# Reordering the steady-state step across PE, ScalarE, VectorE and GpSimd, with mixing, moments, mask-making and counting deferred one step

A Trainium2 kernel in raw Bass, reviewed for correctness before it was run.

## The reference

~~~python
import numpy as np
import jax
import jax.numpy as jnp
def _softmax(x, axis=-1):
    return jax.nn.softmax(x, axis=axis)
def _gelu(x):
    return jax.nn.gelu(x, approximate=True)
def _silu(x):
    return jax.nn.silu(x)
def _sigmoid(x):
    return jax.nn.sigmoid(x)
def _layernorm(x, axis=-1, eps=1e-05):
    m = jnp.mean(x, axis=axis, keepdims=True)
    v = jnp.var(x, axis=axis, keepdims=True)
    return (x - m) / jnp.sqrt(v + eps)
def _scatter_add(tgt, idx, src, axis=0):
    return tgt.at[idx].add(src)
def _segment_sum(src, seg, n):
    return jax.ops.segment_sum(src, seg, n)
kernel_name = 'mk_adj_seq_d1_adj_r2_39fcec'
def setup_inputs(seed: int=0):
    np.random.seed(seed)
    _w = jnp.asarray
    def _rec_inputs():
        import jax
        import jax.numpy as jnp
        _gk = jax.random.key(seed)
        x = 0.0003765 + 1 * jax.random.normal(jax.random.fold_in(_gk, 1), (64, 128, 256), jnp.float32)
        _w = (1.0 + jnp.arange(128, dtype=jnp.float32)) ** (-0.5)
        _w = _w / _w.mean()
        _pij = jnp.clip(0.0625 * _w[:, None] * _w[None, :], 0.0, 1.0)
        _a = jax.random.uniform(jax.random.fold_in(_gk, 2), (64, 128, 128)) < _pij
        adj = _a.astype(jnp.int32)
        return (x, adj)
    x, adj = _rec_inputs()
    def _L0_gnn_setup():
        import jax, jax.numpy as jnp
        import numpy as np
        B, N, H, D = (8, 512, 256, 4)
        EPS = 1e-08
        LN_EPS = 1e-05
        def _linear(x, W, b):
            return x @ W.T + b
        key = jax.random.key(seed)
        ks = jax.random.split(key, 20)
        inp = {'adj': jax.random.randint(ks[0], (B, N, N), 0, D + 1, dtype=jnp.int32), 'relative_pos': jax.random.randint(ks[1], (B, N, N), 0, 16, dtype=jnp.int32), 'hid': jax.random.normal(ks[2], (B, N, H), dtype=jnp.float32), 'Wd': jax.random.normal(ks[3], (H, D * H), dtype=jnp.float32) * (1.0 / np.sqrt(D * H)), 'bd': jnp.zeros((H,), jnp.float32)}
        s = 1.0 / np.sqrt(H)
        for i, nm in enumerate(['ri', 'rh', 'zi', 'zh', 'ni', 'nh']):
            inp['W' + nm] = jax.random.normal(ks[4 + i], (H, H), dtype=jnp.float32) * s
            inp['b' + nm] = jnp.zeros((H,), jnp.float32)
        inp['gamma'] = jnp.ones((H,), jnp.float32)
        inp['beta'] = jnp.zeros((H,), jnp.float32)
        return inp
    _L0_gnn_all = _L0_gnn_setup()
    _L0_gnn_in = {k: v for k, v in _L0_gnn_all.items() if k in ('Wd', 'bd', 'Wri', 'bri', 'Wrh', 'brh', 'Wzi', 'bzi', 'Wzh', 'bzh', 'Wni', 'bni', 'Wnh', 'bnh', 'gamma', 'beta')}
    del _L0_gnn_all
    return {'x': x, 'adj': adj, 'L0_gnn_Wd': _L0_gnn_in['Wd'], 'L0_gnn_bd': _L0_gnn_in['bd'], 'L0_gnn_Wri': _L0_gnn_in['Wri'], 'L0_gnn_bri': _L0_gnn_in['bri'], 'L0_gnn_Wrh': _L0_gnn_in['Wrh'], 'L0_gnn_brh': _L0_gnn_in['brh'], 'L0_gnn_Wzi': _L0_gnn_in['Wzi'], 'L0_gnn_bzi': _L0_gnn_in['bzi'], 'L0_gnn_Wzh': _L0_gnn_in['Wzh'], 'L0_gnn_bzh': _L0_gnn_in['bzh'], 'L0_gnn_Wni': _L0_gnn_in['Wni'], 'L0_gnn_bni': _L0_gnn_in['bni'], 'L0_gnn_Wnh': _L0_gnn_in['Wnh'], 'L0_gnn_bnh': _L0_gnn_in['bnh'], 'L0_gnn_gamma': _L0_gnn_in['gamma'], 'L0_gnn_beta': _L0_gnn_in['beta']}
def reference(x, adj, L0_gnn_Wd, L0_gnn_bd, L0_gnn_Wri, L0_gnn_bri, L0_gnn_Wrh, L0_gnn_brh, L0_gnn_Wzi, L0_gnn_bzi, L0_gnn_Wzh, L0_gnn_bzh, L0_gnn_Wni, L0_gnn_bni, L0_gnn_Wnh, L0_gnn_bnh, L0_gnn_gamma, L0_gnn_beta):
    import jax
    import jax.numpy as jnp
    def _L0_gnn_ref(adj, relative_pos, hid, Wd, bd, Wri, bri, Wrh, brh, Wzi, bzi, Wzh, bzh, Wni, bni, Wnh, bnh, gamma, beta):
        import jax, jax.numpy as jnp
        import numpy as np
        B, N, H, D = (8, 512, 256, 4)
        EPS = 1e-08
        LN_EPS = 1e-05
        def _linear(x, W, b):
            return x @ W.T + b
        dt = hid.dtype
        labels = jnp.arange(1, D + 1, dtype=adj.dtype)
        mask = (adj[None] == labels[:, None, None, None]).astype(dt)
        weight = mask / (jnp.sum(mask, axis=-1, keepdims=True) + EPS)
        agg = jnp.einsum('dbmn,bnh->bmdh', weight, hid).reshape(hid.shape[0], hid.shape[1], D * H)
        out = jax.nn.relu(_linear(agg, Wd, bd))
        r = jax.nn.sigmoid(_linear(out, Wri, bri) + _linear(hid, Wrh, brh))
        z = jax.nn.sigmoid(_linear(out, Wzi, bzi) + _linear(hid, Wzh, bzh))
        n = jnp.tanh(_linear(out, Wni, bni) + r * _linear(hid, Wnh, bnh))
        out = (1.0 - z) * n + z * hid
        mu = jnp.mean(out, axis=-1, keepdims=True)
        var = jnp.var(out, axis=-1, keepdims=True)
        return (out - mu) / jnp.sqrt(var + LN_EPS) * gamma + beta
    x = _L0_gnn_ref(adj, adj, x, L0_gnn_Wd, L0_gnn_bd, L0_gnn_Wri, L0_gnn_bri, L0_gnn_Wrh, L0_gnn_brh, L0_gnn_Wzi, L0_gnn_bzi, L0_gnn_Wzh, L0_gnn_bzh, L0_gnn_Wni, L0_gnn_bni, L0_gnn_Wnh, L0_gnn_bnh, L0_gnn_gamma, L0_gnn_beta)
    return x
_drawn_inputs = setup_inputs
def setup_inputs(seed=0):
    import zlib
    import numpy as np
    out = dict(_drawn_inputs(seed))
    spreads = {'L0_gnn_bd': (0.0, 0.1),
     'L0_gnn_bri': (0.0, 0.66),
     'L0_gnn_brh': (0.0, 0.615),
     'L0_gnn_bzi': (0.0, 0.1),
     'L0_gnn_bzh': (0.0, 0.1),
     'L0_gnn_bni': (0.0, 0.1),
     'L0_gnn_bnh': (0.0, 0.1),
     'L0_gnn_gamma': (1.0, 0.2),
     'L0_gnn_beta': (0.0, 0.1)}
    factors = {'L0_gnn_Wri': 2.797}
    for name, (base, spread) in spreads.items():
        noise = np.random.default_rng([zlib.crc32(name.encode()), seed]).standard_normal(out[name].shape)
        drawn = base * np.exp(spread * noise) if base else spread * noise
        out[name] = jnp.asarray(drawn.astype(out[name].dtype))
    for name, factor in factors.items():
        out[name] = (out[name] * factor).astype(out[name].dtype)
    return out
~~~

## The kernel before

This version passed the check below.

Parts that the change does not touch are left out, as marked.

~~~python
import concourse.bass as bass
from concourse import mybir
from contextlib import ExitStack
GRAPHS, N, H, D = 64, 128, 256, 4
EPS, LN_EPS = 1e-8, 1e-5
HC = H // 128
PAIRS = GRAPHS // 2
LAG_GATES = 2
LAG_MIX = LAG_GATES + 1
LAG_NORM = LAG_MIX + 1
STEPS = PAIRS + LAG_NORM
XRING = 4
BODY = XRING
HEAD = 2
YS = 4
YPAIRS = PAIRS - YS
FIRST = 6
ROUNDS = 6
LAST = FIRST + ROUNDS * BODY
ODD, EVEN = 1, 0
GATE = 3 * 128
A21, A22, A11, A12, S1, S3, S2, S4 = range(8)
B11, B21, B22, T1, T2, T3, T4, B12 = range(8)
WBLOCKS = 8
PLAIN = 3
ASKED = (B11, B21, B12, B22, T1, T2, T3, T4)
PLAIN_BLOCKS = ASKED[:4]
SUMS = ASKED[4:]
def gnn_kernel(nc, x, xT, adjT, wdT, wgT, bd, vectors, out):
    f32, f32r, bf16, i32 = mybir.dt.float32, mybir.dt.float32r, mybir.dt.bfloat16, mybir.dt.int32
    ALU, ACT = mybir.AluOpType, mybir.ActivationFunctionType
    ctx = ExitStack()
    with ctx:
        def sb(name, shape, dt=f32):
            return ctx.enter_context(nc.sbuf_tensor(name, shape, dt))
        def bank(name):
            return ctx.enter_context(nc.psum_tensor(name, [128, 512], f32))
        def sem(name):
            return ctx.enter_context(nc.semaphore(name))
# ... lines 40 to 346 left out
        def _(pe):
# ... lines 348 to 451 left out
            def step(i, up):
# ... lines 453 to 552 left out
                if has_pair(q):
                    pe.wait_ge(u3_ready, up(q))
                    product(alpha, A22, T4).then_inc(p4_done, 1)
                    pe.wait_ge(c22_ready, up(q + 1))
                    product(gamma, S4, B22).then_inc(p3_done, 1)
                if has_pair(i):
                    p_part(i, 1, False)
                if has_pair(i + 1):
                    count(i + 1)
            def fast_step(i, up):
                q, n, slot = i - LAG_GATES, i - YS + 1, i % XRING
                def y_product(dst, left, w, first=False):
                    return three_passes(dst[:, :], x_hi[:, slot, left, :], x_lo[:, slot, left, :], *wd_block(w), first=first)
                def product(dst, left, w):
                    three_passes(dst[:, 0:GATE], x_hi[:, q % XRING, left, :], x_lo[:, q % XRING, left, :],
                                 wx_hi[:, w, :], wx_lo[:, w, :])
# ... lines 569 to 571 left out
                if n == 1:
                    pe.wait_ge(ylo_ready[0], 2 * YS)
                else:
                    pe.wait_ge(yl21_ready, up(n - 1))
                y_product(y_alpha, A11, B11, True).then_inc(yp1_done, 1)
                pe.wait_ge(alpha_loaded, up(q + 1))
                pe.wait_ge(olo_ready, up(q + 1))
                product(alpha, A11, B11).then_inc(p1_done, 1)
                pe.wait_ge(p_scaled, up(4 * i, 4))
                p_products(i - 1, 1, True)
                pe.wait_ge(y11_seeded, up(n))
                if n == 1:
                    pe.wait_ge(wdt_ready, 3)
                y_product(y_alpha, S2, T2).then_inc(yp6_done, 1)
                y_product(beta, A12, B21).then_inc(yp2_done, 1)
                pe.wait_ge(out_ready, up(2 * i, 2))
                pe.wait_ge(counts_ready, up(i + 1))
                transposes()
                pe.wait_ge(gamma_loaded, up(q + 1))
                pe.wait_ge(oslo_ready, up(q))
                product(gamma, S1, T1).then_inc(p5_done, 1)
                pe.wait_ge(u2y_ready, up(n))
                y_product(y_alpha, S3, T3).then_inc(yp7_done, 1)
                if n == 1:
                    pe.wait_ge(ylo_ready[1], 2 * YS)
                else:
                    pe.wait_ge(y12_ready, up(n - 1))
                y_product(y_gamma, S1, T1, True).then_inc(yp5_done, 1)
                pe.wait_ge(beta_seeded, up(q + 1))
                product(alpha, S2, T2).then_inc(p6_done, 1)
                product(beta, A12, B21).then_inc(p2_done, 1)
                pe.wait_ge(u3y_ready, up(n))
                if n == 1:
                    pe.wait_ge(wdt_ready, 4)
                y_product(y_alpha, A22, T4).then_inc(yp4_done, 1)
                pe.wait_ge(u2_ready, up(q))
                product(alpha, S3, T3).then_inc(p7_done, 1)
                pe.wait_ge(y22_ready, up(n))
                y_product(y_gamma, S4, B22).then_inc(yp3_done, 1)
                pe.wait_ge(yl21_ready, up(n))
                pe.wait_ge(yl22_ready, up(n))
                pe.wait_ge(out_ready, up(2 * i, 2))
                p_products(i, 0, False)
                pe.wait_ge(u3_ready, up(q))
                product(alpha, A22, T4).then_inc(p4_done, 1)
                pe.wait_ge(p_scaled, up(4 * i + 2, 4))
                p_products(i, 0, True)
                pe.wait_ge(c22_ready, up(q + 1))
                product(gamma, S4, B22).then_inc(p3_done, 1)
                if has_pair(i + 1):
                    pe.wait_ge(masks_ready, up(D * (i + 2), D))
                    pe.wait_ge(olo_ready, up(i))
                    counted(i + 1)
                pe.wait_ge(yl11_ready, up(n))
                pe.wait_ge(yl12_ready, up(n))
                pe.wait_ge(out_ready, up(2 * i + 1, 2))
                p_products(i, 1, False)
            def tail():
                q, last, slot = PAIRS - 2, PAIRS - 1, (PAIRS - 1) % XRING
                def product(dst, left, w):
                    three_passes(dst[:, 0:GATE], x_hi[:, q % XRING, left, :], x_lo[:, q % XRING, left, :],
                                 wx_hi[:, w, :], wx_lo[:, w, :])
# ... lines 634 to 640 left out
                pe.wait_ge(alpha_loaded, PAIRS - 1)
                pe.wait_ge(olo_ready, PAIRS - 1)
                product(alpha, A11, B11).then_inc(p1_done, 1)
                pe.wait_ge(p_scaled, 4 * PAIRS)
                p_products(last, 1, True)
                pe.wait_ge(gamma_loaded, PAIRS - 1)
                pe.wait_ge(oslo_ready, PAIRS - 2)
                product(gamma, S1, T1).then_inc(p5_done, 1)
                pe.wait_ge(beta_seeded, PAIRS - 1)
                product(alpha, S2, T2).then_inc(p6_done, 1)
                pe.wait_ge(out_ready, 2 * PAIRS)
                transposes()
# ... lines 653 to 675 left out
        def _(act):
# ... lines 677 to 748 left out
            def step(i, up):
# ... lines 750 to 841 left out
                if has_pair(i - 1):
# ... lines 843 to 845 left out
                    nc.scalar.activation(o_hi[:, (i - 1) % 2, 3:7, :], o_sums[:, 1:5, :], ACT.Copy)\
                        .then_inc(oshi_ready, 1)
                y_high(1, 1)
                if i == HEAD:
# ... lines 850 to 854 left out
                    act.wait_ge(p3_done, 1)
                    nc.scalar.activation(c_sb[:, ODD, 1, :], mix[:, :], ACT.Copy).then_inc(c12_ready, 1)
                if has_pair(q):
                    act.wait_ge(p4_done, up(q + 1))
                    if q >= 1:
                        act.wait_ge(pre_ready, up(q))
                        act.wait_ge(rz_ready, up(q))
                    nc.scalar.activation(c_sb[:, 0, 0, :], alpha[:, :], ACT.Copy).then_inc(c21_ready, 1)
                act.wait_ge(c21_ready, up(i - 1))
                nc.scalar.activation(alpha[:, :], vec_rows[:, 0:512], ACT.Copy).then_inc(alpha_loaded, 1)
            def fast_step(i, up):
                q, m, n = i - LAG_GATES, i - LAG_MIX, i - YS + 1
                def scale(k, g):
                    act.wait_ge(p_first, up(2 * k + g + 1, 2))
                    act.wait_ge(ratio_ready, up(k + 1))
                    for b in range(2):
                        nc.scalar.activation(p_bank[:, b * H:(b + 1) * H], p_bank[:, b * H:(b + 1) * H], ACT.Copy,
                                             scale=ratio[:, k % 2, g, b:b + 1]).then_inc(p_scaled, 1)
                scale(i - 1, 1)
                if has_pair(i + 1):
                    k = i + 1
                    act.wait_ge(xsum_ready, up(3 * k, 3))
                    act.wait_ge(p3_done, up(i - 2))
                    nc.scalar.activation(x_hi[:, k % XRING, :, :], x_f[:, k % 2, :, :], ACT.Copy).then_inc(xhi_ready, 1)
                act.wait_ge(yp1_done, up(n))
                act.wait_ge(c11_ready, up(q))
                nc.scalar.activation(beta[:, :], y_alpha[:, :], ACT.Copy).then_inc(y11_seeded, 1)
                act.wait_ge(c12_ready, up(q))
                nc.scalar.activation(gamma[:, :], bias_step[:, :], ACT.Copy).then_inc(gamma_loaded, 1)
                if n == 1:
                    act.wait_ge(wdt_sum, 4)
                    act.wait_ge(y_done[1], 2 * YS)
                    nc.scalar.activation(wd_block(T4)[0], wd_sum_of[T4], ACT.Copy).then_inc(wdt_hi_ready, 1)
                act.wait_ge(c21_ready, up(m + 1))
                act.wait_ge(c22_ready, up(m + 1))
                act.wait_ge(zpart_ready, up(m))
                act.wait_ge(rn_ready, up(m))
                nc.scalar.activation(rz_sb[:, :, :, :], c_sb[:, :, :, 128:GATE], ACT.Sigmoid).then_inc(rz_ready, 1)
                act.wait_ge(yp6_done, up(n))
                if n >= 2:
                    act.wait_ge(yl12_ready, up(n - 1))
                nc.scalar.activation(u2_y[:, :], y_alpha[:, :], ACT.Copy).then_inc(u2y_ready, 1)
                act.wait_ge(yp2_done, up(n))
                nc.scalar.activation(y_hi[:, ODD, half(0)], beta[:, :], ACT.Copy).then_inc(yh11_ready, 1)
                act.wait_ge(t_done, up(i))
                act.wait_ge(p3_done, up(i - 2))
                nc.scalar.activation(o_hi[:, (i - 1) % 2, 0:3, :],
                                     t_bank[:, N:4 * N].rearrange("p (b n) -> p b n", b=3), ACT.Relu).then_inc(ohi_ready, 1)
                act.wait_ge(osum_ready, up(4 * (i - 1), 4))
                nc.scalar.activation(o_sums[:, A21, :], t_bank[:, 0:N], ACT.Relu).then_inc(relu_ready, 1)
                act.wait_ge(pre_ready, up(m + 1))
                act.wait_ge(mix_ready, up(m))
                nc.scalar.activation(n_sb[:, :], pre_n[:, :], ACT.Tanh).then_inc(tanh_ready, 1)
                act.wait_ge(p1_done, up(q + 1))
                act.wait_ge(yl11_ready, up(n))
                nc.scalar.activation(beta[:, :], alpha[:, :], ACT.Copy).then_inc(beta_seeded, 1)
                act.wait_ge(yp7_done, up(n))
                if n >= 2:
                    act.wait_ge(yl22_ready, up(n - 1))
                nc.scalar.activation(u3_y[:, :], y_alpha[:, :], ACT.Copy).then_inc(u3y_ready, 1)
                act.wait_ge(osum_ready, up(4 * i, 4))
                nc.scalar.activation(o_hi[:, (i - 1) % 2, 3:7, :], o_sums[:, 1:5, :], ACT.Copy).then_inc(oshi_ready, 1)
                act.wait_ge(y22_ready, up(n))
                nc.scalar.activation(y_hi[:, EVEN, half(1)], u3_y[:, :], ACT.Copy).then_inc(yh22_ready, 1)
                act.wait_ge(p6_done, up(q + 1))
                act.wait_ge(c12_ready, up(q))
                nc.scalar.activation(u2_sb[:, :], alpha[:, :], ACT.Copy).then_inc(u2_ready, 1)
                act.wait_ge(p2_done, up(q + 1))
                act.wait_ge(pre_ready, up(q))
                act.wait_ge(rz_ready, up(q))
                nc.scalar.activation(c_sb[:, ODD, 0, :], beta[:, :], ACT.Copy).then_inc(c11_ready, 1)
                act.wait_ge(yp4_done, up(n))
                nc.scalar.activation(y_hi[:, EVEN, half(0)], y_alpha[:, :], ACT.Copy).then_inc(yh21_ready, 1)
                act.wait_ge(p7_done, up(q + 1))
                act.wait_ge(c22_ready, up(q))
                nc.scalar.activation(u3_sb[:, :], alpha[:, :], ACT.Copy).then_inc(u3_ready, 1)
                scale(i, 0)
                act.wait_ge(y12_ready, up(n))
                nc.scalar.activation(y_hi[:, ODD, half(1)], u2_y[:, :], ACT.Copy).then_inc(yh12_ready, 1)
                act.wait_ge(p4_done, up(q + 1))
                nc.scalar.activation(c_sb[:, EVEN, 0, :], alpha[:, :], ACT.Copy).then_inc(c21_ready, 1)
                act.wait_ge(c21_ready, up(i - 1))
                nc.scalar.activation(alpha[:, :], vec_rows[:, 0:512], ACT.Copy).then_inc(alpha_loaded, 1)
            def tail():
# ... lines 939 to 941 left out
                def sigmoid(k):
                    for ready in (c11_ready, c21_ready, c22_ready, c12_ready):
                        act.wait_ge(ready, k + 1)
                    act.wait_ge(zpart_ready, k)
                    act.wait_ge(rn_ready, k)
                    nc.scalar.activation(rz_sb[:, :, :, :], c_sb[:, :, :, 128:GATE], ACT.Sigmoid).then_inc(rz_ready, 1)
                def tanh(k):
                    act.wait_ge(pre_ready, k + 1)
                    act.wait_ge(mix_ready, k)
                    nc.scalar.activation(n_sb[:, :], pre_n[:, :], ACT.Tanh).then_inc(tanh_ready, 1)
                def evict(g, src, done, signal):
                    act.wait_ge(done, last)
                    act.wait_ge(pre_ready, last - 1)
                    act.wait_ge(rz_ready, last - 1)
                    nc.scalar.activation(c_sb[:, g, 0, :], src[:, :], ACT.Copy).then_inc(signal, 1)
# ... lines 957 to 1029 left out
        def _(dve):
# ... lines 1031 to 1116 left out
            def step(i, up):
# ... lines 1118 to 1262 left out
                if q >= 1:
                    dve.wait_ge(p3_done, up(q + 1))
                    dve.wait_ge(u2_ready, up(q))
                    if q >= 1:
                        dve.wait_ge(pre_ready, up(q))
                        dve.wait_ge(rz_ready, up(q))
                    nc.vector.tensor_tensor(c_sb[:, 1, 1, :], gamma[:, :], u2_sb[:, :], ALU.add).then_inc(c12_ready, 1)
            def fast_step(i, up):
                q, m, j, n = i - LAG_GATES, i - LAG_MIX, i - LAG_NORM, i - YS + 1
                def sum_labels(k, g):
                    dve.wait_ge(p_done, up(2 * k + g + 1, 2))
                    dve.wait_ge(t_done, up(k))
                    nc.vector.scalar_tensor_tensor(out_rows[:, g, :], p_bank[:, 0:H], rcount[:, k % 2, g, 1:2],
                                                   bd_rows[:, :], ALU.mult, ALU.add).then_inc(half_ready, 1)
                    dve.wait_ge(half_ready, up(2 * k + g + 1, 2))
                    nc.vector.scalar_tensor_tensor(out_rows[:, g, :], p_bank[:, H:2 * H], rcount[:, k % 2, g, 3:4],
                                                   out_rows[:, g, :], ALU.mult, ALU.add).then_inc(out_ready, 1)
                def norm_centre(g):
                    dve.wait_ge(mv_ready, up(2 * j + 2, 2))
                    nc.vector.scalar_tensor_tensor(mix[:, g * H:(g + 1) * H], mix[:, g * H:(g + 1) * H],
                                                   mean_var[:, g, 0:1], vec_rows[:, gamma_rows],
                                                   ALU.subtract, ALU.mult).then_inc(scaled_ready, 1)
                dve.wait_ge(count_done, up(i + 1))
                dve.wait_ge(half_ready, up(2 * i - 2, 2))
                nc.vector.tensor_scalar(counts[:, i % 2, :, :], t_bank[:, 0:2 * D].rearrange("p (g d) -> p g d", g=2),
                                        EPS, None, ALU.add).then_inc(counts_ready, 1)
                norm_centre(0)
                dve.wait_ge(counts_ready, up(i + 1))
                dve.wait_ge(out_ready, up(2 * i - 2, 2))
                nc.vector.reciprocal(rcount[:, i % 2, :, :], counts[:, i % 2, :, :]).then_inc(rcount_ready, 1)
                norm_centre(1)
                dve.wait_ge(rcount_ready, up(i + 1))
                nc.vector.tensor_tensor(ratio[:, i % 2, :, :], rcount[:, i % 2, :, 0:4:2],
                                        counts[:, i % 2, :, 1:4:2], ALU.mult).then_inc(ratio_ready, 1)
                dve.wait_ge(rstd_ready, up(j + 1))
                if j >= 2:
                    dve.wait_ge(stored[j % 2], up(16 * (j // 2), 8))
                for g in range(2):
                    dve.wait_ge(scaled_ready, up(2 * j + g + 1, 2))
                    nc.vector.scalar_tensor_tensor(normed[:, j % 2, g, :], mix[:, g * H:(g + 1) * H],
                                                   rstd[:, g:g + 1], vec_rows[:, beta_rows],
                                                   ALU.mult, ALU.add).then_inc(result_ready, 1)
                sum_labels(i - 1, 1)
                if n == 1:
                    dve.wait_ge(wdt_hi_ready, 4)
                    hi, lo = wd_block(T4)
                    nc.vector.tensor_tensor(*split_lo(lo, wd_sum_of[T4], hi)).then_inc(wdt_ready, 1)
                dve.wait_ge(rz_ready, up(m + 1))
                dve.wait_ge(pre_ready, up(m))
                dve.wait_ge(result_ready, up(2 * m, 2))
                nc.vector.tensor_tensor(mix[:, :].rearrange("p (g j f) -> p g j f", g=2, j=2), c_sb[:, :, :, 0:128],
                                        rz_sb[:, :, 0, :].rearrange("p g (j f) -> p g j f", j=2), ALU.mult)\
                    .then_inc(rn_ready, 1)
                dve.wait_ge(rn_ready, up(m + 1))
                dve.wait_ge(tanh_ready, up(m))
                nc.vector.tensor_tensor(pre_n[:, :].rearrange("p (g j f) -> p g j f", g=2, j=2),
                                        mix[:, :].rearrange("p (g j f) -> p g j f", g=2, j=2),
                                        c_sb[:, :, :, GATE:512], ALU.add).then_inc(pre_ready, 1)
                dve.wait_ge(yh11_ready, up(n))
                nc.vector.tensor_tensor(*split_lo(y_lo[:, ODD, half(0)], beta[:, :], y_hi[:, ODD, half(0)]))\
                    .then_inc(yl11_ready, 1)
                blocks = t_bank[:, :].rearrange("p (b n) -> p b n", b=4)
                dve.wait_ge(relu_ready, up(i))
                dve.wait_ge(oslo_ready, up(i - 2))
                nc.vector.scalar_tensor_tensor(o_sums[:, S1 - 3, :], blocks[:, A22, :], 0.0, o_sums[:, A21, :],
                                               ALU.max, ALU.add).then_inc(osum_ready, 1)
                nc.vector.scalar_tensor_tensor(o_sums[:, S3 - 3, :], blocks[:, A11, :], 0.0, o_sums[:, A21, :],
                                               ALU.max, ALU.subtract).then_inc(osum_ready, 1)
                dve.wait_ge(osum_ready, up(4 * i - 2, 4))
                nc.vector.scalar_tensor_tensor(o_sums[:, S2 - 3, :], blocks[:, A11, :], 0.0, o_sums[:, S1 - 3, :],
                                               ALU.max, ALU.subtract).then_inc(osum_ready, 1)
                dve.wait_ge(ohi_ready, up(i))
                nc.vector.scalar_tensor_tensor(o_lo[:, (i - 1) % 2, 0:3, :], blocks[:, 1:4, :], 0.0,
                                               o_hi[:, (i - 1) % 2, 0:3, :].bitcast(f32),
                                               ALU.max, ALU.subtract).then_inc(olo_ready, 1)
                dve.wait_ge(osum_ready, up(4 * i - 1, 4))
                nc.vector.scalar_tensor_tensor(o_sums[:, S4 - 3, :], blocks[:, A12, :], 0.0, o_sums[:, S2 - 3, :],
                                               ALU.max, ALU.add).then_inc(osum_ready, 1)
                dve.wait_ge(yp5_done, up(n))
                dve.wait_ge(u3y_ready, up(n))
                nc.vector.tensor_tensor(u3_y[:, :], y_gamma[:, :], u3_y[:, :], ALU.add).then_inc(y22_ready, 1)
                dve.wait_ge(zpart_ready, up(m + 1))
                dve.wait_ge(pre_ready, up(m + 1))
                nc.vector.tensor_tensor(mix[:, :], z_part[:, :], n_sb[:, :], ALU.add).then_inc(mix_ready, 1)
                dve.wait_ge(mix_ready, up(m + 1))
                dve.wait_ge(mv_ready, up(2 * m, 2))
                for g in range(2):
                    nc.vector.bn_stats(stats[:, g, :], mix[:, g * H:(g + 1) * H]).then_inc(stats_ready[g], 1)
                dve.wait_ge(yh21_ready, up(n))
                nc.vector.tensor_tensor(*split_lo(y_lo[:, EVEN, half(0)], y_alpha[:, :], y_hi[:, EVEN, half(0)]))\
                    .then_inc(yl21_ready, 1)
                for g in range(2):
                    dve.wait_ge(vec_loaded, 32)
                    dve.wait_ge(stats_ready[g], up(m + 1))
                    nc.vector.bn_aggr(mean_var[:, g, :], stats[:, g, :]).then_inc(mv_ready, 1)
                dve.wait_ge(p5_done, up(q + 1))
                dve.wait_ge(u3_ready, up(q))
                dve.wait_ge(pre_ready, up(q))
                dve.wait_ge(rz_ready, up(q))
                nc.vector.tensor_tensor(c_sb[:, EVEN, 1, :], gamma[:, :], u3_sb[:, :], ALU.add).then_inc(c22_ready, 1)
                dve.wait_ge(yp3_done, up(n))
                dve.wait_ge(u2y_ready, up(n))
                nc.vector.tensor_tensor(u2_y[:, :], y_gamma[:, :], u2_y[:, :], ALU.add).then_inc(y12_ready, 1)
                if has_pair(i + 1):
                    dve.wait_ge(p_done, up(2 * i, 2))
                    make_masks(i + 1, up(16 * ((i + 1) // 2 + 1), 8))
                sum_labels(i, 0)
                dve.wait_ge(p3_done, up(q + 1))
                dve.wait_ge(u2_ready, up(q))
                nc.vector.tensor_tensor(c_sb[:, ODD, 1, :], gamma[:, :], u2_sb[:, :], ALU.add).then_inc(c12_ready, 1)
            def tail():
                last = PAIRS - 1
                def centre(k, g):
                    dve.wait_ge(mv_ready, 2 * k + 2)
                    nc.vector.scalar_tensor_tensor(mix[:, g * H:(g + 1) * H], mix[:, g * H:(g + 1) * H],
                                                   mean_var[:, g, 0:1], vec_rows[:, gamma_rows],
                                                   ALU.subtract, ALU.mult).then_inc(scaled_ready, 1)
                def normal(k):
                    dve.wait_ge(rstd_ready, k + 1)
                    dve.wait_ge(stored[k % 2], 16 * (k // 2))
                    for g in range(2):
                        dve.wait_ge(scaled_ready, 2 * k + g + 1)
                        nc.vector.scalar_tensor_tensor(normed[:, k % 2, g, :], mix[:, g * H:(g + 1) * H],
                                                       rstd[:, g:g + 1], vec_rows[:, beta_rows],
                                                       ALU.mult, ALU.add).then_inc(result_ready, 1)
                def hidden(k, place):
                    if k == last - 1:
                        dve.wait_ge(late_r_ready, 1)
                    else:
                        dve.wait_ge(rz_ready, k + 1)
                    dve.wait_ge(pre_ready, k)
                    four = lambda t: t.rearrange("p (g j f) -> p g j f", g=2, j=2)
                    nc.vector.tensor_tensor(four(place[:, :]), c_sb[:, :, :, 0:128],
# ... lines 1396 to 1434 left out
                def end_stats_of(g, n):
                    dve.wait_ge(end_mix_ready, n)
                    nc.vector.bn_stats(end_stats[:, g, :], end_mix[g]).then_inc(end_stats_ready, 1)
                def end_mean(g, n):
                    dve.wait_ge(end_stats_ready, n)
                    nc.vector.bn_aggr(end_mv[:, g, :], end_stats[:, g, :]).then_inc(end_mv_ready, 1)
                def end_centre(g, n):
                    dve.wait_ge(end_mv_ready, n)
                    nc.vector.scalar_tensor_tensor(end_mix[g], end_mix[g], end_mv[:, g, 0:1],
                                                   vec_rows[:, gamma_rows], ALU.subtract, ALU.mult).then_inc(end_centred, 1)
                def end_normal(g, n):
                    dve.wait_ge(end_centred, n)
                    dve.wait_ge(end_rstd_ready, n)
                    nc.vector.scalar_tensor_tensor(end_out[:, g, :], end_mix[g], end_rstd[:, g:g + 1],
                                                   vec_rows[:, beta_rows], ALU.mult, ALU.add).then_inc(end_ready[g], 1)
                centre(last - 3, 0)
                centre(last - 3, 1)
                dve.wait_ge(p_done, 2 * PAIRS)
                dve.wait_ge(t_done, last)
                nc.vector.scalar_tensor_tensor(out_rows[:, 1, :], p_bank[:, 0:H], rcount[:, last % 2, 1, 1:2],
                                               bd_rows[:, :], ALU.mult, ALU.add).then_inc(half_ready, 1)
                dve.wait_ge(half_ready, 2 * PAIRS)
                nc.vector.scalar_tensor_tensor(out_rows[:, 1, :], p_bank[:, H:2 * H], rcount[:, last % 2, 1, 3:4],
                                               out_rows[:, 1, :], ALU.mult, ALU.add).then_inc(out_ready, 1)
                dve.wait_ge(y12_ready, YPAIRS)
                hidden(last - 2, y_bank[1])
                normal(last - 3)
# ... lines 1462 to 1465 left out
                nc.vector.tensor_tensor(*split_lo(o_lo[:, last % 2, 3, :], blocks[:, 0, :], o_hi[:, last % 2, 3, :]))\
                    .then_inc(olo_ready, 1)
                dve.wait_ge(p5_done, last)
                dve.wait_ge(u3_ready, last - 1)
                dve.wait_ge(rz_ready, last - 1)
                nc.vector.tensor_tensor(c_sb[:, EVEN, 1, :], gamma[:, :], u3_sb[:, :], ALU.add).then_inc(c22_ready, 1)
                dve.wait_ge(result_ready, 2 * (last - 2))
                mixed(last - 2)
                dve.wait_ge(p3_done, last)
                dve.wait_ge(u2_ready, last - 1)
                nc.vector.tensor_tensor(c_sb[:, ODD, 1, :], gamma[:, :], u2_sb[:, :], ALU.add).then_inc(c12_ready, 1)
                moments(last - 2)
                dve.wait_ge(c12_ready, last)
# ... lines 1479 to 1512 left out
        def _(pool):
# ... lines 1514 to 1566 left out
            def step(i, up):
# ... lines 1568 to 1591 left out
                if has_pair(m):
# ... lines 1593 to 1599 left out
                    if m >= 1:
                        pool.wait_ge(mix_ready, up(m))
                    nc.gpsimd.tensor_tensor(z_part[:, :].rearrange("p (g f) -> p g f", g=2), rz_sb[:, :, 1, :],
                                            from_n[:, :].rearrange("p (g f) -> p g f", g=2), ALU.mult)\
                        .then_inc(zpart_ready, 1)
                if i == HEAD:
                    weights_o(T1)
                    weights_o(T2)
                if has_pair(i - 1):
                    pool.wait_ge(oshi_ready, up(i))
                    if i >= 4:
                        pool.wait_ge(p3_done, up(i - 2))
                    nc.gpsimd.tensor_tensor(*split_lo(o_lo[:, (i - 1) % 2, 3:7, :], o_sums[:, 1:5, :],
                                                      o_hi[:, (i - 1) % 2, 3:7, :])).then_inc(oslo_ready, 1)
                if i == HEAD:
                    weights_o(T3)
                    weights_o(T4)
                if has_pair(m):
                    pool.wait_ge(mv_ready, up(2 * m + 2, 2))
                    nc.gpsimd.tensor_tensor(var_eps[:, :], mean_var[:, :, 1], ln_eps[:, :], ALU.add)\
                        .then_inc(ve_ready, 1)
                    if m >= 1:
                        pool.wait_ge(result_ready, up(2 * m, 2))
                    pool.wait_ge(ve_ready, up(m + 1))
                    nc.gpsimd.tensor_tensor(rstd[:, :], var_eps[:, :], power[:, :], ALU.pow).then_inc(rstd_ready, 1)
            def fast_step(i, up):
                m, n = i - LAG_MIX, i - YS + 1
                if n == 1:
                    sum_blocks(i + 1, up, 16 * ((i + 1) // 2 + 1))
                if has_pair(i + 1):
                    k = i + 1
                    pool.wait_ge(xhi_ready, up(k - 1))
                    nc.gpsimd.tensor_tensor(*split_lo(x_lo[:, k % XRING, :, :], x_f[:, k % 2, :, :],
                                                      x_hi[:, k % XRING, :, :])).then_inc(xlo_ready, 1)
                if has_pair(i + 2):
                    sum_blocks(i + 2, up, up(16 * ((i + 2) // 2 + 1), 8))
                pool.wait_ge(tanh_ready, up(m + 1))
                pool.wait_ge(rows_loaded[m % 2], up(16 * (m // 2 + 1), 8))
                pool.wait_ge(zpart_ready, up(m))
                nc.gpsimd.tensor_tensor(from_n[:, :], x_rows[:, m % 2, :, :].rearrange("p g f -> p (g f)"), n_sb[:, :],
                                        ALU.subtract).then_inc(from_ready, 1)
                pool.wait_ge(from_ready, up(m + 1))
                pool.wait_ge(mix_ready, up(m))
                nc.gpsimd.tensor_tensor(z_part[:, :].rearrange("p (g f) -> p g f", g=2), rz_sb[:, :, 1, :],
                                        from_n[:, :].rearrange("p (g f) -> p g f", g=2), ALU.mult).then_inc(zpart_ready, 1)
                pool.wait_ge(yh22_ready, up(n))
                nc.gpsimd.tensor_tensor(*split_lo(y_lo[:, EVEN, half(1)], u3_y[:, :], y_hi[:, EVEN, half(1)]))\
                    .then_inc(yl22_ready, 1)
                pool.wait_ge(oshi_ready, up(i))
                pool.wait_ge(p3_done, up(i - 2))
                nc.gpsimd.tensor_tensor(*split_lo(o_lo[:, (i - 1) % 2, 3:7, :], o_sums[:, 1:5, :],
                                                  o_hi[:, (i - 1) % 2, 3:7, :])).then_inc(oslo_ready, 1)
                pool.wait_ge(mv_ready, up(2 * m + 2, 2))
                nc.gpsimd.tensor_tensor(var_eps[:, :], mean_var[:, :, 1], ln_eps[:, :], ALU.add).then_inc(ve_ready, 1)
                pool.wait_ge(result_ready, up(2 * m, 2))
                pool.wait_ge(ve_ready, up(m + 1))
                nc.gpsimd.tensor_tensor(rstd[:, :], var_eps[:, :], power[:, :], ALU.pow).then_inc(rstd_ready, 1)
                pool.wait_ge(yh12_ready, up(n))
                nc.gpsimd.tensor_tensor(*split_lo(y_lo[:, ODD, half(1)], u2_y[:, :], y_hi[:, ODD, half(1)]))\
                    .then_inc(yl12_ready, 1)
            def tail():
                last = PAIRS - 1
                def mixing(m):
                    pool.wait_ge(tanh_ready, m + 1)
                    pool.wait_ge(rows_loaded[m % 2], 16 * (m // 2 + 1))
                    pool.wait_ge(zpart_ready, m)
                    nc.gpsimd.tensor_tensor(from_n[:, :], x_rows[:, m % 2, :, :].rearrange("p g f -> p (g f)"), n_sb[:, :],
                                            ALU.subtract).then_inc(from_ready, 1)
                    pool.wait_ge(from_ready, m + 1)
                    pool.wait_ge(mix_ready, m)
                    nc.gpsimd.tensor_tensor(z_part[:, :].rearrange("p (g f) -> p g f", g=2), rz_sb[:, :, 1, :],
                                            from_n[:, :].rearrange("p (g f) -> p g f", g=2), ALU.mult)\
                        .then_inc(zpart_ready, 1)
                def root(m):
                    pool.wait_ge(mv_ready, 2 * m + 2)
                    nc.gpsimd.tensor_tensor(var_eps[:, :], mean_var[:, :, 1], ln_eps[:, :], ALU.add).then_inc(ve_ready, 1)
                    pool.wait_ge(ve_ready, m + 1)
                    nc.gpsimd.tensor_tensor(rstd[:, :], var_eps[:, :], power[:, :], ALU.pow).then_inc(rstd_ready, 1)
                def end_root(g, n):
                    pool.wait_ge(end_mv_ready, n)
                    nc.gpsimd.tensor_tensor(end_ve[:, g:g + 1], end_mv[:, g, 1:2], ln_eps[:, 0:1], ALU.add)                        .then_inc(end_ve_ready, 1)
                    pool.wait_ge(end_ve_ready, n)
                    nc.gpsimd.tensor_tensor(end_rstd[:, g:g + 1], end_ve[:, g:g + 1], power[:, 0:1], ALU.pow)                        .then_inc(end_rstd_ready, 1)
                def add_beta(m, n):
                    pool.wait_ge(late_scaled, 2 * n)
                    nc.gpsimd.tensor_tensor(normed[:, m % 2, :, :], normed[:, m % 2, :, :],
                                            vec_rows[:, beta_rows].unsqueeze(1).broadcast_to([128, 2, H]), ALU.add)\
                        .then_inc(late_ready, 1)
                mixing(last - 2)
                pool.wait_ge(result_ready, 2 * (last - 2))
                root(last - 2)
                mixing(last - 1)
                pool.wait_ge(mix_ready, last)
                add_beta(last - 2, 1)
                root(last - 1)
# ... lines 1695 to 1700 left out
def kernel(x, adj, L0_gnn_Wd, L0_gnn_bd, L0_gnn_Wri, L0_gnn_bri, L0_gnn_Wrh, L0_gnn_brh, L0_gnn_Wzi, L0_gnn_bzi,
# ... lines 1702 to 1730 left out
    args = [nc.dram_tensor(f"in_{n}", a.shape, mybir.dt.from_np(a.dtype), kind="ExternalInput").ap()
            for n, a in arrays.items()]
    args.append(nc.dram_tensor("out", (PAIRS, N, 2 * H), mybir.dt.float32, kind="ExternalOutput").ap())
# ... lines 1734 to 1737 left out
~~~

## The change

The steady-state step is rescheduled so that each engine reaches the work others wait for sooner. Mixing, layer-norm moments and the reciprocal root for pair `m` move out of step `i` to the front of the next step, where the pair is called `j`. Masks and label counts for pair `i` are likewise made in step `i` rather than step `i - 1`. Evictions and splits that feed PE are pulled ahead of less urgent work, and the tail gains the stages that the last fast step no longer performs.

~~~diff
--- before.py
+++ after.py
@@ -576,21 +576,25 @@
                 y_product(y_alpha, A11, B11, True).then_inc(yp1_done, 1)
                 pe.wait_ge(alpha_loaded, up(q + 1))
                 pe.wait_ge(olo_ready, up(q + 1))
                 product(alpha, A11, B11).then_inc(p1_done, 1)
+                if n >= 2:
+                    pe.wait_ge(masks_ready, up(D * (i + 1), D))
+                    pe.wait_ge(olo_ready, up(i - 1))
+                    counted(i)
                 pe.wait_ge(p_scaled, up(4 * i, 4))
                 p_products(i - 1, 1, True)
                 pe.wait_ge(y11_seeded, up(n))
                 if n == 1:
                     pe.wait_ge(wdt_ready, 3)
                 y_product(y_alpha, S2, T2).then_inc(yp6_done, 1)
                 y_product(beta, A12, B21).then_inc(yp2_done, 1)
+                pe.wait_ge(gamma_loaded, up(q + 1))
+                pe.wait_ge(oslo_ready, up(q))
+                product(gamma, S1, T1).then_inc(p5_done, 1)
                 pe.wait_ge(out_ready, up(2 * i, 2))
                 pe.wait_ge(counts_ready, up(i + 1))
                 transposes()
-                pe.wait_ge(gamma_loaded, up(q + 1))
-                pe.wait_ge(oslo_ready, up(q))
-                product(gamma, S1, T1).then_inc(p5_done, 1)
                 pe.wait_ge(u2y_ready, up(n))
                 y_product(y_alpha, S3, T3).then_inc(yp7_done, 1)
                 if n == 1:
                     pe.wait_ge(ylo_ready[1], 2 * YS)
@@ -617,12 +621,8 @@
                 pe.wait_ge(p_scaled, up(4 * i + 2, 4))
                 p_products(i, 0, True)
                 pe.wait_ge(c22_ready, up(q + 1))
                 product(gamma, S4, B22).then_inc(p3_done, 1)
-                if has_pair(i + 1):
-                    pe.wait_ge(masks_ready, up(D * (i + 2), D))
-                    pe.wait_ge(olo_ready, up(i))
-                    counted(i + 1)
                 pe.wait_ge(yl11_ready, up(n))
                 pe.wait_ge(yl12_ready, up(n))
                 pe.wait_ge(out_ready, up(2 * i + 1, 2))
                 p_products(i, 1, False)
@@ -870,16 +870,16 @@
                     for b in range(2):
                         nc.scalar.activation(p_bank[:, b * H:(b + 1) * H], p_bank[:, b * H:(b + 1) * H], ACT.Copy,
                                              scale=ratio[:, k % 2, g, b:b + 1]).then_inc(p_scaled, 1)
                 scale(i - 1, 1)
+                act.wait_ge(yp1_done, up(n))
+                act.wait_ge(c11_ready, up(q))
+                nc.scalar.activation(beta[:, :], y_alpha[:, :], ACT.Copy).then_inc(y11_seeded, 1)
                 if has_pair(i + 1):
                     k = i + 1
                     act.wait_ge(xsum_ready, up(3 * k, 3))
                     act.wait_ge(p3_done, up(i - 2))
                     nc.scalar.activation(x_hi[:, k % XRING, :, :], x_f[:, k % 2, :, :], ACT.Copy).then_inc(xhi_ready, 1)
-                act.wait_ge(yp1_done, up(n))
-                act.wait_ge(c11_ready, up(q))
-                nc.scalar.activation(beta[:, :], y_alpha[:, :], ACT.Copy).then_inc(y11_seeded, 1)
                 act.wait_ge(c12_ready, up(q))
                 nc.scalar.activation(gamma[:, :], bias_step[:, :], ACT.Copy).then_inc(gamma_loaded, 1)
                 if n == 1:
                     act.wait_ge(wdt_sum, 4)
@@ -901,20 +901,18 @@
                 nc.scalar.activation(o_hi[:, (i - 1) % 2, 0:3, :],
                                      t_bank[:, N:4 * N].rearrange("p (b n) -> p b n", b=3), ACT.Relu).then_inc(ohi_ready, 1)
                 act.wait_ge(osum_ready, up(4 * (i - 1), 4))
                 nc.scalar.activation(o_sums[:, A21, :], t_bank[:, 0:N], ACT.Relu).then_inc(relu_ready, 1)
-                act.wait_ge(pre_ready, up(m + 1))
-                act.wait_ge(mix_ready, up(m))
-                nc.scalar.activation(n_sb[:, :], pre_n[:, :], ACT.Tanh).then_inc(tanh_ready, 1)
                 act.wait_ge(p1_done, up(q + 1))
                 act.wait_ge(yl11_ready, up(n))
                 nc.scalar.activation(beta[:, :], alpha[:, :], ACT.Copy).then_inc(beta_seeded, 1)
                 act.wait_ge(yp7_done, up(n))
                 if n >= 2:
                     act.wait_ge(yl22_ready, up(n - 1))
                 nc.scalar.activation(u3_y[:, :], y_alpha[:, :], ACT.Copy).then_inc(u3y_ready, 1)
-                act.wait_ge(osum_ready, up(4 * i, 4))
-                nc.scalar.activation(o_hi[:, (i - 1) % 2, 3:7, :], o_sums[:, 1:5, :], ACT.Copy).then_inc(oshi_ready, 1)
+                act.wait_ge(pre_ready, up(m + 1))
+                act.wait_ge(mix_ready, up(m))
+                nc.scalar.activation(n_sb[:, :], pre_n[:, :], ACT.Tanh).then_inc(tanh_ready, 1)
                 act.wait_ge(y22_ready, up(n))
                 nc.scalar.activation(y_hi[:, EVEN, half(1)], u3_y[:, :], ACT.Copy).then_inc(yh22_ready, 1)
                 act.wait_ge(p6_done, up(q + 1))
                 act.wait_ge(c12_ready, up(q))
@@ -924,8 +922,10 @@
                 act.wait_ge(rz_ready, up(q))
                 nc.scalar.activation(c_sb[:, ODD, 0, :], beta[:, :], ACT.Copy).then_inc(c11_ready, 1)
                 act.wait_ge(yp4_done, up(n))
                 nc.scalar.activation(y_hi[:, EVEN, half(0)], y_alpha[:, :], ACT.Copy).then_inc(yh21_ready, 1)
+                act.wait_ge(osum_ready, up(4 * i, 4))
+                nc.scalar.activation(o_hi[:, (i - 1) % 2, 3:7, :], o_sums[:, 1:5, :], ACT.Copy).then_inc(oshi_ready, 1)
                 act.wait_ge(p7_done, up(q + 1))
                 act.wait_ge(c22_ready, up(q))
                 nc.scalar.activation(u3_sb[:, :], alpha[:, :], ACT.Copy).then_inc(u3_ready, 1)
                 scale(i, 0)
@@ -1281,29 +1281,46 @@
                     dve.wait_ge(mv_ready, up(2 * j + 2, 2))
                     nc.vector.scalar_tensor_tensor(mix[:, g * H:(g + 1) * H], mix[:, g * H:(g + 1) * H],
                                                    mean_var[:, g, 0:1], vec_rows[:, gamma_rows],
                                                    ALU.subtract, ALU.mult).then_inc(scaled_ready, 1)
+                if n >= 2:
+                    dve.wait_ge(zpart_ready, up(j + 1))
+                    dve.wait_ge(pre_ready, up(j + 1))
+                    nc.vector.tensor_tensor(mix[:, :], z_part[:, :], n_sb[:, :], ALU.add).then_inc(mix_ready, 1)
+                    dve.wait_ge(p_done, up(2 * i - 2, 2))
+                    make_masks(i, up(16 * (i // 2 + 1), 8))
+                    dve.wait_ge(mix_ready, up(j + 1))
+                    dve.wait_ge(mv_ready, up(2 * j, 2))
+                    for g in range(2):
+                        nc.vector.bn_stats(stats[:, g, :], mix[:, g * H:(g + 1) * H]).then_inc(stats_ready[g], 1)
+                    for g in range(2):
+                        dve.wait_ge(vec_loaded, 32)
+                        dve.wait_ge(stats_ready[g], up(j + 1))
+                        nc.vector.bn_aggr(mean_var[:, g, :], stats[:, g, :]).then_inc(mv_ready, 1)
+                norm_centre(0)
                 dve.wait_ge(count_done, up(i + 1))
                 dve.wait_ge(half_ready, up(2 * i - 2, 2))
                 nc.vector.tensor_scalar(counts[:, i % 2, :, :], t_bank[:, 0:2 * D].rearrange("p (g d) -> p g d", g=2),
                                         EPS, None, ALU.add).then_inc(counts_ready, 1)
-                norm_centre(0)
+                norm_centre(1)
                 dve.wait_ge(counts_ready, up(i + 1))
                 dve.wait_ge(out_ready, up(2 * i - 2, 2))
                 nc.vector.reciprocal(rcount[:, i % 2, :, :], counts[:, i % 2, :, :]).then_inc(rcount_ready, 1)
-                norm_centre(1)
+                sum_labels(i - 1, 1)
                 dve.wait_ge(rcount_ready, up(i + 1))
                 nc.vector.tensor_tensor(ratio[:, i % 2, :, :], rcount[:, i % 2, :, 0:4:2],
                                         counts[:, i % 2, :, 1:4:2], ALU.mult).then_inc(ratio_ready, 1)
+                dve.wait_ge(yh11_ready, up(n))
+                nc.vector.tensor_tensor(*split_lo(y_lo[:, ODD, half(0)], beta[:, :], y_hi[:, ODD, half(0)]))\
+                    .then_inc(yl11_ready, 1)
                 dve.wait_ge(rstd_ready, up(j + 1))
                 if j >= 2:
                     dve.wait_ge(stored[j % 2], up(16 * (j // 2), 8))
                 for g in range(2):
                     dve.wait_ge(scaled_ready, up(2 * j + g + 1, 2))
                     nc.vector.scalar_tensor_tensor(normed[:, j % 2, g, :], mix[:, g * H:(g + 1) * H],
                                                    rstd[:, g:g + 1], vec_rows[:, beta_rows],
                                                    ALU.mult, ALU.add).then_inc(result_ready, 1)
-                sum_labels(i - 1, 1)
                 if n == 1:
                     dve.wait_ge(wdt_hi_ready, 4)
                     hi, lo = wd_block(T4)
                     nc.vector.tensor_tensor(*split_lo(lo, wd_sum_of[T4], hi)).then_inc(wdt_ready, 1)
@@ -1317,11 +1334,11 @@
                 dve.wait_ge(tanh_ready, up(m))
                 nc.vector.tensor_tensor(pre_n[:, :].rearrange("p (g j f) -> p g j f", g=2, j=2),
                                         mix[:, :].rearrange("p (g j f) -> p g j f", g=2, j=2),
                                         c_sb[:, :, :, GATE:512], ALU.add).then_inc(pre_ready, 1)
-                dve.wait_ge(yh11_ready, up(n))
-                nc.vector.tensor_tensor(*split_lo(y_lo[:, ODD, half(0)], beta[:, :], y_hi[:, ODD, half(0)]))\
-                    .then_inc(yl11_ready, 1)
+                dve.wait_ge(yp5_done, up(n))
+                dve.wait_ge(u3y_ready, up(n))
+                nc.vector.tensor_tensor(u3_y[:, :], y_gamma[:, :], u3_y[:, :], ALU.add).then_inc(y22_ready, 1)
                 blocks = t_bank[:, :].rearrange("p (b n) -> p b n", b=4)
                 dve.wait_ge(relu_ready, up(i))
                 dve.wait_ge(oslo_ready, up(i - 2))
                 nc.vector.scalar_tensor_tensor(o_sums[:, S1 - 3, :], blocks[:, A22, :], 0.0, o_sums[:, A21, :],
@@ -1337,36 +1354,19 @@
                                                ALU.max, ALU.subtract).then_inc(olo_ready, 1)
                 dve.wait_ge(osum_ready, up(4 * i - 1, 4))
                 nc.vector.scalar_tensor_tensor(o_sums[:, S4 - 3, :], blocks[:, A12, :], 0.0, o_sums[:, S2 - 3, :],
                                                ALU.max, ALU.add).then_inc(osum_ready, 1)
-                dve.wait_ge(yp5_done, up(n))
-                dve.wait_ge(u3y_ready, up(n))
-                nc.vector.tensor_tensor(u3_y[:, :], y_gamma[:, :], u3_y[:, :], ALU.add).then_inc(y22_ready, 1)
-                dve.wait_ge(zpart_ready, up(m + 1))
-                dve.wait_ge(pre_ready, up(m + 1))
-                nc.vector.tensor_tensor(mix[:, :], z_part[:, :], n_sb[:, :], ALU.add).then_inc(mix_ready, 1)
-                dve.wait_ge(mix_ready, up(m + 1))
-                dve.wait_ge(mv_ready, up(2 * m, 2))
-                for g in range(2):
-                    nc.vector.bn_stats(stats[:, g, :], mix[:, g * H:(g + 1) * H]).then_inc(stats_ready[g], 1)
                 dve.wait_ge(yh21_ready, up(n))
                 nc.vector.tensor_tensor(*split_lo(y_lo[:, EVEN, half(0)], y_alpha[:, :], y_hi[:, EVEN, half(0)]))\
                     .then_inc(yl21_ready, 1)
-                for g in range(2):
-                    dve.wait_ge(vec_loaded, 32)
-                    dve.wait_ge(stats_ready[g], up(m + 1))
-                    nc.vector.bn_aggr(mean_var[:, g, :], stats[:, g, :]).then_inc(mv_ready, 1)
+                dve.wait_ge(yp3_done, up(n))
+                dve.wait_ge(u2y_ready, up(n))
+                nc.vector.tensor_tensor(u2_y[:, :], y_gamma[:, :], u2_y[:, :], ALU.add).then_inc(y12_ready, 1)
                 dve.wait_ge(p5_done, up(q + 1))
                 dve.wait_ge(u3_ready, up(q))
                 dve.wait_ge(pre_ready, up(q))
                 dve.wait_ge(rz_ready, up(q))
                 nc.vector.tensor_tensor(c_sb[:, EVEN, 1, :], gamma[:, :], u3_sb[:, :], ALU.add).then_inc(c22_ready, 1)
-                dve.wait_ge(yp3_done, up(n))
-                dve.wait_ge(u2y_ready, up(n))
-                nc.vector.tensor_tensor(u2_y[:, :], y_gamma[:, :], u2_y[:, :], ALU.add).then_inc(y12_ready, 1)
-                if has_pair(i + 1):
-                    dve.wait_ge(p_done, up(2 * i, 2))
-                    make_masks(i + 1, up(16 * ((i + 1) // 2 + 1), 8))
                 sum_labels(i, 0)
                 dve.wait_ge(p3_done, up(q + 1))
                 dve.wait_ge(u2_ready, up(q))
                 nc.vector.tensor_tensor(c_sb[:, ODD, 1, :], gamma[:, :], u2_sb[:, :], ALU.add).then_inc(c12_ready, 1)
@@ -1446,8 +1446,10 @@
                     dve.wait_ge(end_centred, n)
                     dve.wait_ge(end_rstd_ready, n)
                     nc.vector.scalar_tensor_tensor(end_out[:, g, :], end_mix[g], end_rstd[:, g:g + 1],
                                                    vec_rows[:, beta_rows], ALU.mult, ALU.add).then_inc(end_ready[g], 1)
+                mixed(last - 3)
+                moments(last - 3)
                 centre(last - 3, 0)
                 centre(last - 3, 1)
                 dve.wait_ge(p_done, 2 * PAIRS)
                 dve.wait_ge(t_done, last)
@@ -1622,9 +1624,15 @@
                         pool.wait_ge(result_ready, up(2 * m, 2))
                     pool.wait_ge(ve_ready, up(m + 1))
                     nc.gpsimd.tensor_tensor(rstd[:, :], var_eps[:, :], power[:, :], ALU.pow).then_inc(rstd_ready, 1)
             def fast_step(i, up):
-                m, n = i - LAG_MIX, i - YS + 1
+                m, j, n = i - LAG_MIX, i - LAG_NORM, i - YS + 1
+                if n >= 2:
+                    pool.wait_ge(mv_ready, up(2 * j + 2, 2))
+                    nc.gpsimd.tensor_tensor(var_eps[:, :], mean_var[:, :, 1], ln_eps[:, :], ALU.add).then_inc(ve_ready, 1)
+                    pool.wait_ge(result_ready, up(2 * j, 2))
+                    pool.wait_ge(ve_ready, up(j + 1))
+                    nc.gpsimd.tensor_tensor(rstd[:, :], var_eps[:, :], power[:, :], ALU.pow).then_inc(rstd_ready, 1)
                 if n == 1:
                     sum_blocks(i + 1, up, 16 * ((i + 1) // 2 + 1))
                 if has_pair(i + 1):
                     k = i + 1
@@ -1637,24 +1645,19 @@
                 pool.wait_ge(rows_loaded[m % 2], up(16 * (m // 2 + 1), 8))
                 pool.wait_ge(zpart_ready, up(m))
                 nc.gpsimd.tensor_tensor(from_n[:, :], x_rows[:, m % 2, :, :].rearrange("p g f -> p (g f)"), n_sb[:, :],
                                         ALU.subtract).then_inc(from_ready, 1)
+                pool.wait_ge(yh22_ready, up(n))
+                nc.gpsimd.tensor_tensor(*split_lo(y_lo[:, EVEN, half(1)], u3_y[:, :], y_hi[:, EVEN, half(1)]))\
+                    .then_inc(yl22_ready, 1)
                 pool.wait_ge(from_ready, up(m + 1))
                 pool.wait_ge(mix_ready, up(m))
                 nc.gpsimd.tensor_tensor(z_part[:, :].rearrange("p (g f) -> p g f", g=2), rz_sb[:, :, 1, :],
                                         from_n[:, :].rearrange("p (g f) -> p g f", g=2), ALU.mult).then_inc(zpart_ready, 1)
-                pool.wait_ge(yh22_ready, up(n))
-                nc.gpsimd.tensor_tensor(*split_lo(y_lo[:, EVEN, half(1)], u3_y[:, :], y_hi[:, EVEN, half(1)]))\
-                    .then_inc(yl22_ready, 1)
                 pool.wait_ge(oshi_ready, up(i))
                 pool.wait_ge(p3_done, up(i - 2))
                 nc.gpsimd.tensor_tensor(*split_lo(o_lo[:, (i - 1) % 2, 3:7, :], o_sums[:, 1:5, :],
                                                   o_hi[:, (i - 1) % 2, 3:7, :])).then_inc(oslo_ready, 1)
-                pool.wait_ge(mv_ready, up(2 * m + 2, 2))
-                nc.gpsimd.tensor_tensor(var_eps[:, :], mean_var[:, :, 1], ln_eps[:, :], ALU.add).then_inc(ve_ready, 1)
-                pool.wait_ge(result_ready, up(2 * m, 2))
-                pool.wait_ge(ve_ready, up(m + 1))
-                nc.gpsimd.tensor_tensor(rstd[:, :], var_eps[:, :], power[:, :], ALU.pow).then_inc(rstd_ready, 1)
                 pool.wait_ge(yh12_ready, up(n))
                 nc.gpsimd.tensor_tensor(*split_lo(y_lo[:, ODD, half(1)], u2_y[:, :], y_hi[:, ODD, half(1)]))\
                     .then_inc(yl12_ready, 1)
             def tail():
@@ -1684,8 +1687,9 @@
                     pool.wait_ge(late_scaled, 2 * n)
                     nc.gpsimd.tensor_tensor(normed[:, m % 2, :, :], normed[:, m % 2, :, :],
                                             vec_rows[:, beta_rows].unsqueeze(1).broadcast_to([128, 2, H]), ALU.add)\
                         .then_inc(late_ready, 1)
+                root(last - 3)
                 mixing(last - 2)
                 pool.wait_ge(result_ready, 2 * (last - 2))
                 root(last - 2)
                 mixing(last - 1)
~~~

## The check

The check is the build for the chip, then a run in the instruction-level simulator with its race detector on. The run must end, and the outputs must be finite and agree with the reference within bounds. The ways it can end:

A. it passes
B. a data race: two accesses to the same memory (SBUF, PSUM or DRAM) that nothing orders, a PSUM bank conflict among them
C. a semaphore race: a wait that different increments can meet, or an increment or clear that is not ordered with a wait and can change what the wait sees
D. deadlock or hang: instructions wait on each other for ever, whether the build finds the cycle, the simulator stops, or the run times out
E. NaN or inf turns up in an output or on the way
F. wrong values: finite, but they differ from the reference by more than the check allows
G. a read of memory that was never written or still holds another tile's data, or an access out of bounds
H. the build refuses the kernel: no space, an operand or instruction that the hardware rules do not allow, or a check of the builder such as low-precision accumulation
I. the chip stops the program with an error

## The review, before the run

Fast steps run i = 4..31, with q = i-2, m = n = i-3 and j = i-4. Step 4 has n = 1. The tail acts as step 32.

**Counts at the seams.**
- `step(3)` already mixes pair 0, takes its moments and root, and does `count(i + 1)` for pair 4. Step 4 therefore skips the `n >= 2` blocks.
- Steps 5..31 handle j = 1..27, and the tail adds `mixed(last - 3)`, `moments(last - 3)` and `root(last - 3)` for pair 28. The later tail calls start at 29, so no pair is missed or done twice.
- Masks and counts cover i = 5..31 after pair 4. The waits shift with them: `masks_ready` D(i+1), `p_done` 2i-2, adjacency 16(i//2+1) at rate 8.

**Deadlock, traced through one step.**
- VectorE begins with `zpart_ready` j+1 and `pre_ready` j+1, both from step i-1. Masks need `p_done` 2i-2 and the adjacency load.
- PE reaches `counted(i)` after p1, with no need of later work in step i. That releases `counts_ready`.
- `scale(i - 1, 1)` needs the old ratio and `p_first` 2i, then `p_done` 2i releases `sum_labels(i - 1, 1)`.
- The early `yl11` needs `yh11`, hence `yp2` and `y11_seeded`; none of these needs the later `normed`, `rn` or `pre`.
- GpSimd now starts with `mv_ready` 2j+2, which VectorE produces without any GpSimd work of step i.
- Tanh comes after `u3_y`, and VectorE's `y22` after `pre`. Tanh needs `pre`; `u3_y` needs `yl11` only through `beta_seeded`. There is no loop.
- GpSimd's `yl22` now precedes `z_part`; `yh22` needs `y22`, not `zpart_ready` m+1.
- ACT's later `oshi_ready` needs S4, which is ready before `yl21`. `scale(i, 0)` gets `p_first` 2i+1 once `yl22` lands.

**Hidden loader queue.** Later masks delay adjacency buffer release. The new mask's prerequisites add the rest of step i-1's PE and VectorE work, but no load that the old ones lacked. At step 4 the result now also depends on x(5), so a store of pair 0 queued before that load would hang. That is unlikely with prefetching.

**t_bank.** `counted(i)` overwrites columns last used by step i-1's transposes. `olo_ready` i-1 covers most readers. The later S4 read precedes `c22` on VectorE, and PE waited for `c22_ready` in step i-1. Transposes still wait for `counts_ready` i+1.

**mix, z_part, n_sb.**
- The deferred add overwrites `mix` only after `pre_ready` j+1, the last read of `rn`'s product.
- Tanh and the next `z_part` write wait for `mix_ready` m = j+1.
- `rn` waits for `result_ready` 2m.

**mean_var and rstd.**
- `bn_aggr(j)` follows the previous step's `rstd_ready` wait, so GpSimd has read the old variance.
- The fast root keeps `result_ready` 2j.
- `root(last - 3)` has no such wait. However, `mv_ready` 58 comes after VectorE passed `result_ready` 56 before `rn(28)`, so pair 27's `rstd` reads are finished.

**p5 before transposes.** `gamma_loaded` q+1 orders the seed, and `c12_ready` q orders the old read. Reading `oslo_ready` q as exact requires pair 0 to skip that increment. VectorE's i-2 wait and the tail's PAIRS-2 agree with that. For n >= 2, PE's earlier `yl12_ready` wait also follows `oslo`.

**Split buffers.** `y_lo[:, ODD, half(0)]` is read by `p_products(i - 1, 1, True)`. That precedes `yp2` on PE, and `yl11` waits through `yh11`. The `beta = alpha` copy still waits for `yl11_ready`. `u2_y` and `u3_y` keep their `yl12` and `yl22` guards.

**counts, rcount, ratio.** Moving `sum_labels` before `ratio` uses the other parity of `rcount`. The old `ratio[i % 2]` reader finished before `p_done` 2i-2.

**Numerics and build.** The arithmetic, shapes, dtypes and accumulation flags of visible code do not change. The initial `has_written` state for the seeded banks is unaffected.

The place that deserves least trust is the tail: `mixed` and `moments` are hidden and are now called for a new pair. Their existing calls for last-2 suggest ordinary parameterised bodies.

Chances: A 84%, B 6%, C 1%, D 5%, E 0.5%, F 2%, G 0.5%, H 0.5%, I 0.5%.

Forecast: A.

## The result

The version passed the check. It also gave the right result on a Trainium2 chip.

## Which parts matter

Each of these was run through the same check:

- the change without its part at lines 874 to 916 (from `if has_pair(i + 1):`) of the kernel before: failed with a data race ("RaceCondition: Single-core race (core 0) / WRITE(o_hi) without proper synchronization with prior op READ(o_hi) which is Pool instruction #62, but this WRITE is only synchronized with Pool instructions through #54. / Prior Instruction I-3868 :  PL TensorTensor wait:S[p3_done]>=2 out=[dt.float32r@o_lo_set+1280:[[1792, 128], [1, 512]]] in=[dt.float32@o_sums_set+128:[[640, 128], [1, 512]], dt.float32@o_hi_set+1280:[[1792, 128], [1, 512]]] op=AluOpType.subtract  update:S[oslo_ready]++1")
- the change without its part at lines 1297 to 1350 (from `dve.wait_ge(rstd_ready, up(j + 1))`) of the kernel before: failed with a data race ("RaceCondition: Single-core race (core 0) / WRITE(out_rows) without proper synchronization with prior op WRITE(out_rows) which is DVE instruction #112, but this WRITE is only synchronized with DVE instructions through #111. / Prior Instruction I-2876 : DVE TensorScalarPtr wait:S[half_ready]>=8 out=[dt.float32@out_rows_set+256:[[512, 128], [1, 256]]] in=[dt.float32@p_bank_set+256:[[512, 128], [1, 256]], dt.float32@rcount_set+15:[[16, 128], [1, 1]], dt.float32@out_rows_set+256:[[512, 128], [1, 256]]] op0=AluOpType.mult reverse0=False op1=AluOpType.add rever")
- the change without its part at lines 1354 to 1626 (from `for g in range(2):`) of the kernel before: deadlocked ("DeadlockException: Deadlock detected! / simulate(): machine quiescent with 23 timeline(s) still parked — deadlock: /   core 0 I-2058: parked on SemWait { wait: SyncWait { sync_type: semaphore, id: 164, ant_name: Some("y12_ready"), wait_mode: sem_ge_imm, wait_value: Some(1), wait_reg: None }, receive_overhead_ns: 8 }")

## Why

The change holds because each deferred stage moved whole: old call removed, new call added, indices renamed from `m` to `j` or from `i + 1` to `i`, first and last pairs handled.

**The three left-out parts.** Each left a move half done.

- Lines 874 to 916 put the old `oshi_ready` copy back, while the new copy after `yh21_ready` stayed. The copy then ran twice per step. The reported GpSimd read has `wait:S[p3_done]>=2`, which is `up(i - 2)` at i = 4. Its offset 1280 = 896 + 3·128 is slot 1, blocks 3:7. The second copy rewrites those bytes, and nothing makes it wait for that read.
- Lines 1297 to 1350 kept the old `sum_labels(i - 1, 1)` beside the new one. The prior write waited for `half_ready` 8, so 2k + 2 = 8, k = 3, i = 4. The repeated call's first write to `out_rows[:, 1, :]` waits for `p_done` and `t_done`, not `out_ready`.
- Lines 1354 to 1626 kept `bn_aggr` late in the step, before the `c22_ready` add, while the add into `mix` and `bn_stats` had gone to the `if n >= 2` block. In VectorE code order of step 4, `bn_aggr` asks `stats_ready` for m + 1 = 2. Only `bn_stats` for pair 1 gives that, and it now stands in step 5 of the same engine. The `y12_ready` add comes after that wait, so `y12_ready` stays at 0. The report shows a wait on it for 1, which fits ScalarE's `act.wait_ge(y12_ready, up(n))` at n = 1; the report does not name the engine.

**mix.** The deferred add follows `dve.wait_ge(pre_ready, up(j + 1))`, after the last read of the gate product. The next product waits for `result_ready` 2m. The next tanh and the next `z_part` write wait for `mix_ready` m, which is j + 1. The tanh also waits for `pre_ready` m + 1, which itself lies behind the wait for `result_ready` 2m.

**stats, mean_var, rstd.** `bn_stats` waits for `mv_ready` 2j. VectorE passed `rstd_ready` j in the previous step, so the old variance has been read. GpSimd's root waits for `mv_ready` 2j + 2 and `result_ready` 2j. It now opens the GpSimd step, but of GpSimd the printed waits at VectorE's front ask only for `zpart_ready` j + 1, from the step before, so they form no loop.

**Counting in t_bank.** `counted(i)` stands after `pe.wait_ge(olo_ready, up(q + 1))`, and q + 1 = i - 1. The S4 read comes after the `olo_ready` op on VectorE. It precedes the `c22_ready` add, for which PE waited in step i - 1. That add waits for `u3_ready`, and ScalarE makes that copy after its wait for all four `osum_ready` increments, so semaphores order the S4 read too. Transposes still wait for `counts_ready` i + 1.

**sum_labels before ratio.** It needs `p_done` 2i, hence `scale(i - 1, 1)`, which asks `ratio_ready` for i, supplied in step i - 1. Had it needed the ratio of pair i, VectorE would have waited for itself (not run). It reads the other parity of `rcount`.

**Early yl11.** PE issues `p_products(i - 1, 1, True)` before `yp2`. `yh11` waits for `yp2_done`, and the split waits for `yh11`.

**The end.** Fast steps do the deferred work for j = 1 to 27. `mixed(last - 3)`, `moments(last - 3)` and `root(last - 3)` serve pair 28.

**Not settled.** No run took out a single wait, so none shows that a particular wait is necessary. The bodies of `mixed`, `moments`, `counted` and `make_masks` are left out; the pass covers them only as a whole.

## On a chip

The result states that this version also gave the right result on a Trainium2 chip, so what remains open is whether other timings would expose an order that rests on program order alone. The skill page "VectorE: DVE Perf Modes" warns that a same-engine read after write without a semaphore can be stale on silicon. The page "PSUM — Partial Sum Buffer" says two engines in one bank and quadrant at once raise an error; nothing shown reports either here.

## The review in hindsight

The review was right, and the seam count was a main part of its case: "Steps 5..31 handle j = 1..27, and the tail adds" the three calls for pair 28, "so no pair is missed or done twice." The third left-out run fails on a wait left ahead of its moved producer, and the first two are stages done twice.

Its `t_bank` step also went past the obvious `olo_ready` wait and closed the later S4 read through `c22_ready`.

Some places got no treatment of their own. The swap of the `x_hi` copy and the `y11_seeded` copy on ScalarE is not discussed. The reuse of `stats` is not named either, though `dve.wait_ge(mv_ready, up(2 * j, 2))` closes it. The worry about a store queued ahead of a load stayed a guess about left-out lines; the pass answers it for this check.

## What to carry to other kernels

When a pipelined stage moves to another place or a later step, check that the old copy is gone and that its producers and consumers moved with it. A copy left behind raced in two of the runs here, and a wait left ahead of its moved producer on the same engine deadlocked in the third. At the first and last trips, count which pairs are handled against the values that the waits ask for. In the second run code order on one engine did not order two writes for the race detector, so check which semaphore wait covers the earlier write.
